# A change to a kernel

A Trainium2 kernel in raw Bass. Each change is traced through the code before it is run; then its result is given, and at the end why.

## The inputs

From the reference program:

~~~python
kernel_name = 'mk_xattn_ffn_d2_seqx_r8_8733a9'
~~~

The reference program's inputs, by name, type and shape:

~~~text
x: float32 [8, 128, 128]
ctx_1024: float32 [8, 128, 128]
L0_xattn_wqg: float32 [128]
L0_xattn_bqg: float32 [128]
L0_xattn_wkg: float32 [128]
L0_xattn_bkg: float32 [128]
L0_xattn_wvg: float32 [128]
L0_xattn_bvg: float32 [128]
L0_xattn_wql: float32 [128]
L0_xattn_bql: float32 [128]
L0_xattn_wkl: float32 [128]
L0_xattn_bkl: float32 [128]
L0_xattn_wvl: float32 [128]
L0_xattn_bvl: float32 [128]
L0_xattn_wp: float32 [128]
L0_xattn_bp: float32 [128]
L0_ffn_sim_matrix: float32 [128, 16]
L0_ffn_gates: float32 [16]
L0_ffn_q_proj: float32 [16, 128, 64]
L0_ffn_k_proj: float32 [16, 128, 64]
L0_ffn_v_proj: float32 [16, 128, 64]
L0_ffn_o_proj: float32 [16, 64, 128]
L1_xattn_Wk: float32 [128, 128]
L1_xattn_bk: float32 [128]
L1_xattn_Wq: float32 [128, 128]
L1_xattn_bq: float32 [128]
L1_xattn_Wc: float32 [128, 128]
L1_xattn_bc: float32 [128]
L1_ffn_Wg: float32 [128, 8]
L1_ffn_W1: float32 [8, 128, 176]
L1_ffn_W2: float32 [8, 128, 176]
L1_ffn_W3: float32 [8, 176, 128]
L1_ffn_Ws1: float32 [128, 352]
L1_ffn_Ws2: float32 [128, 352]
L1_ffn_Ws3: float32 [352, 128]
~~~

## The kernel

This version passes the check below. Parts that the changes do not touch are left out, as marked.

~~~python
import math
from contextlib import ExitStack
import concourse.bass as bass
from concourse import mybir
F32 = mybir.dt.float32
F32R = mybir.dt.float32r
BF16 = mybir.dt.bfloat16
I32 = mybir.dt.int32
ALU = mybir.AluOpType
ACT = mybir.ActivationFunctionType
AX = mybir.AxisListType
NB = 8
T = 128
C = 128
H0, D0 = 4, 32
E0, HD = 16, 64
H1, D1 = 16, 8
E1, HID = 8, 176
HS = 2 * HID
HALF = NB // 2
EPS = 1e-5
NEG = -1e30
RUP = HS + E1 * HID
NSHARED = HS // 128
NROUTED = E1 * HID // 128
NCH = NSHARED + NROUTED + 1
S0_SCALE = C ** -0.5
A_SCALE = HD ** -0.5
S1_SCALE = D1 ** -0.5
Q3 = 4 * NB + 3
F4 = Q3 + 4 * NB + 4
LAST = F4 + 2 * NCH + 4
ON_POOL = 2 * NCH - 1
WQG, BQG, WQL, BQL, WVG, BVG, WVL, BVL, WP = range(9)
R_BP, R_BC, R_BK, R_BQ = range(4)
def bc(ap, axis, n):
    a = ap.unsqueeze(axis)
    shape = list(a.shape)
    shape[axis] = n
    return a.to_broadcast(shape)
def diag(tile, start):
    a = tile.rearrange("p h c -> p (h c)")
    return bass.AP(a.tensor, a.offset + start, [list(a.ap[0]), [128 + D1, 8], [1, D1]])
def build(nc, x_d, ctx_d, ctxT_d, cols_d, rows_d, kv_d, wattn_d, wqkv_d, wo_d, wa_d, wb_d, wdn_d, wg_d, out_d):
    starts, ends = {}, {}
    with ExitStack() as ctx:
        def sb(name, shape, dt=F32):
            t = ctx.enter_context(nc.sbuf_tensor(name, shape, dt))
            ends[name] = nc.sbuf_base
            starts[name] = nc.sbuf_base - math.prod(shape[1:]) * mybir.dt.size(dt)
            return t
        def over(name, shape, dt, under, skip=0):
            at = starts[under] + skip
            assert at + math.prod(shape[1:]) * mybir.dt.size(dt) <= ends[under]
            return nc.alloc_sbuf_tensor_at(name, shape, dt, offset=at)
        def sem(name):
            return ctx.enter_context(nc.semaphore(name))
        xr = sb("xr", [T, NB, C])
        cx = sb("cx", [T, NB, C])
        cxT = sb("cxT", [C, NB * T])
        colsim = sb("colsim", [C, 9 + E0])
        cols, sim = colsim[:, 0:9], colsim[:, 9:9 + E0]
        rowv = sb("rowv", [128, 4 * C + E0])
        rows = rowv[:, 0:4 * C].rearrange("p (a c) -> p a c", c=C)
        gates = rowv[:, 4 * C:4 * C + E0]
        kv = sb("kv", [C, 4, D0])
        wattn = sb("wattn", [C, 3, C])
        wqkv = sb("wqkv", [C, E0, 3 * HD])
        wo = sb("wo", [2 * HD, E0 // 2, C])
        wa = sb("wa", [C, RUP])
        wb = sb("wb", [C, RUP])
        wdn = sb("wdn", [128, NCH, C])
        wg = sb("wg", [C, E1])
        ident = sb("ident", [128, 128])
        identb = sb("identb", [128, 128], BF16)
        ones = sb("ones", [128, 128])
        causal = sb("causal", [T, T])
        orderi = sb("orderi", [128, E0], I32)
        order = sb("order", [128, E0])
        wp2 = sb("wp2", [C, 1])
        part16 = sb("part16", [128, E0])
        part8 = sb("part8", [128, E1])
        hmask = sb("hmask", [128, 4])
        sel = sb("sel", [128, E0, 128], BF16)
        sel2 = sb("sel2", [128, E0 // 2, 2, HD], BF16)
        selw = sb("selw", [128, E1, HID], BF16)
        st = sb("st", [128, 4, NB, 6])
        mv = sb("mv", [128, 4, NB, 2])
        ve = sb("ve", [128, 4, NB])
        rstd = sb("rstd", [128, 4, NB])
        hn = sb("hn", [128, NB])
        rhn = sb("rhn", [128, NB])
        xna = sb("xna", [T, NB, C])
        xnb = sb("xnb", [T, NB, C])
# ... lines 95 to 147 left out
        gated, hid = ff[:, 0:2, :], ff[:, 2:4, :]
        outT = xna[:, :, :].rearrange("p b c -> p (b c)").rearrange("p (h n) -> p h n", h=2)
        x4hi = over("x4hi", [C, NB * T], F32R, "wqkv")
        x4lo = over("x4lo", [C, NB * T], F32R, "wqkv", 4 * NB * T)
# ... lines 152 to 154 left out
        wblo = over("wblo", [C, RUP], F32R, "wb")
        wdlo = over("wdlo", [128, NCH, C], F32R, "wdn")
        wparts_up = ks[:, :, :, :].rearrange("p b g t -> p (b g t)")
        wahi, wbhi = wparts_up[:, 0:RUP], wparts_up[:, RUP:2 * RUP]
        wdhi = km[:, :, :, :, :].rearrange("p a g j t -> p (a g j t)")[:, 0:NCH * C].rearrange("p (k c) -> p k c", c=C)
        hparts = qs[:, :, :, :].rearrange("p b g t -> p (b g t)").rearrange("p (k n) -> p k n", n=4 * T)
        hhi, hlo = hparts[:, 0:3, :], hparts[:, 3:6, :]
        PB = [ctx.enter_context(nc.psum_tensor(f"bank{i}", [128, 512], F32)) for i in range(8)]
        ld_x = [sem(f"ld_x{i}") for i in range(2)]
# ... lines 164 to 201 left out
        xn4_ready = sem("xn4_ready"); xn4T_ps = sem("xn4T_ps"); xn4T_ready = sem("xn4T_ready")
        rt_ps = sem("rt_ps"); rt_used = sem("rt_used"); rin_ready = sem("rin_ready"); rex_ready = sem("rex_ready")
        wparts_ready = sem("wparts_ready"); wT_ps = sem("wT_ps"); wT_ready = sem("wT_ready")
        up_ready = sem("up_ready"); gated_ready = sem("gated_ready"); prod_ready = sem("prod_ready")
        hid_ready = sem("hid_ready"); hhi_ready = sem("hhi_ready"); hlo_ready = sem("hlo_ready");
        x4hi_ready = sem("x4hi_ready"); x4lo_ready = sem("x4lo_ready")
        whi_ready = sem("whi_ready"); wlo_ready = sem("wlo_ready"); wdlo_ready = sem("wdlo_ready"); down_done = sem("down_done");
        out_ready = sem("out_ready"); stored = sem("stored")
        def bs(hf):
            return slice(HALF * hf, HALF * hf + HALF)
        def head_rows(h):
            return slice(D0 * h, D0 * h + D0)
        def chunk_rows(ch):
            return min(128, RUP - 128 * ch)
        def is_routed(k):
            return NSHARED <= k % NCH < NSHARED + NROUTED
        def n_routed(k):
            return NROUTED * (k // NCH) + min(max(k % NCH + 1 - NSHARED, 0), NROUTED)
        def routed_chunk(r):
            return (r - 1) // NROUTED * NCH + NSHARED + (r - 1) % NROUTED
        def tail(hf):
            return Q3 + 4 * (HALF * hf + HALF - 1) + 15
        def score_bank(u):
            return (0, 2, 7)[u % 3]
        def key_bank(hf):
            return 0 if hf else 5
        def turned_key_bank(b):
            return (6, 7, 5, 2, 3, 2, 0, 7)[b]
        def query_bank(b):
            return 7 if b < HALF else 6
        def pv_bank(b):
            return 4 if b % 2 == 0 else 5
        def router_bank(hf):
            return 5 if hf else 6
        def weights_in(hf):
            return tail(hf) + 9
        def b_read(eng, k):
            if is_routed(k):
                eng.wait_ge(prod_ready, n_routed(k))
            else:
                eng.wait_ge(hid_ready, k + 1)
        block = ctx.enter_context(nc.Block())
        @block.sync
        def _(sp):
            sp.dma_start(xr[:, bs(0), :], x_d[:, bs(0), :]).then_inc(ld_x[0], 16)
            sp.dma_start(colsim[:, :], cols_d).then_inc(ld_vec, 16)
            sp.dma_start(rowv[:, :], rows_d.partition_broadcast(128)).then_inc(ld_vec, 16)
            sp.dma_start(cx[:, bs(0), :], ctx_d[:, bs(0), :]).then_inc(ld_ctx[0], 16)
            sp.dma_start(xr[:, bs(1), :], x_d[:, bs(1), :]).then_inc(ld_x[1], 16)
            sp.dma_start(cx[:, bs(1), :], ctx_d[:, bs(1), :]).then_inc(ld_ctx[1], 16)
            sp.dma_start(cxT[:, :], ctxT_d).then_inc(ld_ctxT, 16)
            sp.dma_start(wattn[:, :, :], wattn_d).then_inc(ld_attn, 16)
            sp.dma_start(wqkv[:, :, :], wqkv_d).then_inc(ld_qkv, 16)
            sp.dma_start(wo[:, :, :], wo_d).then_inc(ld_o, 16)
            sp.dma_start(wa[:, :], wa_d).then_inc(ld_up, 16)
            sp.dma_start(wb[:, :], wb_d).then_inc(ld_up, 16)
            sp.dma_start(wg[:, :], wg_d).then_inc(ld_up, 16)
            full = RUP // 128
            sp.dma_start(wdn[:, 0:full, :], wdn_d[0:full * 128, :].rearrange("(k p) c -> p k c", p=128)).then_inc(ld_dn, 16)
            sp.dma_start(wdn[0:RUP - full * 128, full, :], wdn_d[full * 128:RUP, :]).then_inc(ld_dn, 16)
            for hf in range(2):
                sp.wait_ge(out_ready, hf + 1)
                sp.dma_start(out_d[:, 512 * hf:512 * hf + 512], outT[:, hf, :]).then_inc(stored, 16)
            sp.wait_ge(stored, 32)
        @block.gpsimd
        def _(pool):
            steps = [0]
            def link(ins):
                steps[0] += 1
                ins.then_inc(pool_step, 1)
                pool.wait_ge(pool_step, steps[0])
            link(nc.gpsimd.memset(ident[:, :], 0.0))
            nc.gpsimd.affine_select(out=ident[:, :], in_=ident[:, :], compare_op=ALU.not_equal, fill=1.0, base=0,
                                    pattern=[[-1, 128]], channel_multiplier=1).then_inc(c_id, 1)
            nc.gpsimd.memset(m16[:, :], -0.5).then_inc(c_pool, 1)
            nc.gpsimd.iota(orderi[:, :], [[-1, E0]], base=E0, channel_multiplier=0).then_inc(c_pool, 1)
            def power(dst, src, signal):
                nc.gpsimd.tensor_tensor(dst, src, m16[:, 0:src.shape[1]], ALU.pow).then_inc(signal, 1)
            def rstd_of(n, k, b0, b1):
                pool.wait_ge(ve_ready, n)
                power(rstd[:, k, b0:b1], ve[:, k, b0:b1], rstd_ready)
            pool.wait_ge(c_pool, 2)
            rstd_of(1, 0, 0, HALF)
            rstd_of(2, 0, HALF, NB)
            nc.gpsimd.memset(ex[:, :, :], 0.0).then_inc(zeroed, 1)
            pool.wait_ge(ld_vec, 16 * 6)
            def add_bp(hf):
                pool.wait_ge(xn1_ready, hf + 1)
                nc.gpsimd.tensor_tensor(xr[:, bs(hf), :], xr[:, bs(hf), :], bc(rows[:, R_BP, :], 1, HALF), ALU.add).then_inc(xbp_ready, 1)
            def low_keys(hf):
                pool.wait_ge(khi_ready, hf + 1)
                nc.gpsimd.tensor_tensor(ksp[:, :, 1:4:2, :], bc(kf[:, hf, :].rearrange("p (g c) -> p g c", c=32), 2, 2),
                                        ksp[:, :, 0:4:2, :], ALU.subtract).then_inc(ksp_ready, 1)
            add_bp(0)
            nc.gpsimd.memset(parts[:, :, :], 0.0).then_inc(zeroed, 1)
            link(nc.gpsimd.memset(causal[:, :], 0.0))
            nc.gpsimd.affine_select(out=causal[:, :], in_=causal[:, :], compare_op=ALU.is_ge, fill=NEG, base=0,
                                    pattern=[[-1, T]], channel_multiplier=1).then_inc(c_pool, 1)
            add_bp(1)
            low_keys(0)
            pool.wait_ge(ssq_ready, 1)
            power(sim2[:, :], sim2[:, :], simr_ready)
            for hf in range(2):
                rstd_of(3 + hf, 1, HALF * hf, HALF * hf + HALF)
                pool.wait_ge(hn_ready, hf + 1)
                power(rhn[:, bs(hf)], hn[:, bs(hf)], rhn_ready)
                if hf == 0:
                    low_keys(1)
            pool.wait_ge(ksT_ps, NB)
            nc.gpsimd.memset(wparts[:, :, :], 0.0).then_inc(zeroed, 1)
            link(nc.gpsimd.memset(vm[:, :, :, :], 0.0))
            for p in range(2):
                for g in range(2):
                    ins = nc.gpsimd.memset(diag(vm[:, p, 8 * g:8 * g + 8, :], 64), 1.0)
            link(ins)
            def fill_vm(b):
                if b >= 2:
                    pool.wait_ge(pv_done, 4 * (b - 1))
                for g in range(2):
                    ins = nc.gpsimd.tensor_copy(diag(vm[:, b % 2, 8 * g:8 * g + 8, :], 0),
                                                cx[:, b, 64 * g:64 * g + 64].rearrange("p (h i) -> p h i", i=D1))
                ins.then_inc(vm_ready, 1)
            def mask_k(b):
                pool.wait_ge(ks_ready, b + 1)
                if b >= 2:
                    pool.wait_ge(s3_ready, 4 * (b - 1))
                for g in range(4):
                    ins = nc.gpsimd.tensor_tensor(km[:, b % 2, g, :, :], bc(ks[:, b, g, :].bitcast(F32), 1, 4),
                                                  bc(hmask[:, :], 2, T), ALU.mult)
                ins.then_inc(km_ready, 1)
            def add_bc(b):
                pool.wait_ge(xn3_ready, b + 1)
                nc.gpsimd.tensor_tensor(xr[:, b, :], xr[:, b, :], rows[:, R_BC, :], ALU.add).then_inc(xbc_ready, 1)
# ... lines 335 to 345 left out
            def low_part(dst, src, hi):
                return nc.gpsimd.tensor_tensor(dst, src, hi.bitcast(F32), ALU.subtract)
            def split_x4(hf):
                cols4 = slice(512 * hf, 512 * hf + 512)
                pool.wait_ge(x4hi_ready, hf + 1)
                low_part(x4lo[:, cols4], xn4T[:, cols4], x4hi[:, cols4]).then_inc(x4lo_ready, 1)
            def split_up(ch):
                c = slice(128 * ch, 128 * ch + chunk_rows(ch))
                pool.wait_ge(whi_ready, ch + 1)
                low_part(walo[:, c], wa[:, c], wahi[:, c])
                low_part(wblo[:, c], wb[:, c], wbhi[:, c]).then_inc(wlo_ready, 1)
            def split_hidden(k):
                n = chunk_rows(k % NCH)
                pool.wait_ge(hhi_ready, k + 1)
                if k >= 3:
                    pool.wait_ge(down_done, k - 2)
                low_part(hlo[0:n, k % 3, :], hid[0:n, k % 2, :], hhi[0:n, k % 3, :]).then_inc(hlo_ready, 1)
            for s in range(Q3, LAST):
                for b in range(NB):
# ... lines 365 to 370 left out
                for hf in range(2):
                    if s == tail(hf):
                        split_x4(hf)
                if 0 <= s - F4 + 3 < NCH:
                    split_up(s - F4 + 3)
                if 0 <= s - F4 - 1 < ON_POOL:
                    split_hidden(s - F4 - 1)
        @block.scalar
        def _(act):
# ... lines 380 to 383 left out
            act.wait_ge(ld_ctxT, 16)
            for v, (w, b) in enumerate(((WVG, BVG), (WVL, BVL))):
                nc.scalar.activation(vT[:, v, :], cxT[:, :], ACT.Identity, bias=cols[:, b:b + 1],
                                     scale=cols[:, w:w + 1]).then_inc(vT_ready, 1)
            def exp_channels(hf):
                act.wait_ge(sc_ready, hf + 1)
                nc.scalar.activation(sc2[:, hf, :, :, :], sc[:, hf, :, :, :], ACT.Exp, scale=S0_SCALE).then_inc(sce_ready, 1)
            def take_xn2T(hf):
                act.wait_ge(xn2T_ps, hf + 1)
                nc.scalar.activation(xn2T[:, bs(hf), :].rearrange("p b t -> p (b t)"), PB[6 + hf][:, :], ACT.Copy).then_inc(xn2T_ready, 1)
            def gate_exp(hf):
                act.wait_ge(gin_ready, hf + 1)
                nc.scalar.activation(gex[:, 0:HALF, :], gin[:, 0:HALF, :], ACT.Exp).then_inc(gex_ready, 1)
            def take_rwT(hf):
                act.wait_ge(rwT_ps, hf + 1)
                nc.scalar.activation(rwT[:, bs(hf), :].rearrange("p b t -> p (b t)"), PB[7 if hf else 3][:, 0:256].bitcast(BF16), ACT.Copy).then_inc(rwT_ready, 1)
            def high_keys(hf):
                act.wait_ge(kf_ready, hf + 1)
                if hf == 1:
                    act.wait_ge(ksT_ps, HALF)
                nc.scalar.activation(ksp[:, :, 0:4:2, :].bitcast(F32R), bc(kf[:, hf, :].rearrange("p (g c) -> p g c", c=32), 2, 2),
                                     ACT.Copy).then_inc(khi_ready, 1)
            def take_ks(b):
                act.wait_ge(ksT_ps, b + 1)
                nc.scalar.activation(ks[:, b, :, :].rearrange("p g t -> p (g t)"), PB[turned_key_bank(b)][:, :], ACT.Copy).then_inc(ks_ready, 1)
            exp_channels(0)
            act.wait_ge(c_part, 1)
            nc.scalar.activation(identb[:, :], ident[:, :], ACT.Copy)
            high_keys(0)
            nc.scalar.activation(sel[:, :, :], bc(part16[:, :], 2, 128), ACT.Copy).then_inc(c_sel, 1)
            exp_channels(1)
            for b in range(HALF):
                take_ks(b)
            take_xn2T(0)
            nc.scalar.activation(sel2[:, :, :, :].rearrange("p r j d -> p (r j) d"), bc(part16[:, :], 2, HD), ACT.Copy)
            nc.scalar.activation(selw[:, :, :], bc(part8[:, :], 2, HID), ACT.Copy).then_inc(c_sel, 1)
            high_keys(1)
            take_ks(4)
# ... lines 422 to 426 left out
            def take_qkv(b):
                act.wait_ge(qkv_done, 4 * b + 4)
                if b >= 2:
                    act.wait_ge(aT_ps, b - 1)
                bank = PB[0 if b % 2 == 0 else 2]
                nc.scalar.activation(qk[:, b % 2, :], bank[:, 0:2 * HD], ACT.Copy)
                nc.scalar.activation(v2[:, b % 2, :, :], bc(bank[:, 2 * HD:3 * HD], 1, 2), ACT.Copy).then_inc(qk_ready, 1)
            def take_qkT(b):
                act.wait_ge(qkT_ps, b + 1)
                if b >= 2:
                    act.wait_ge(s2_ps, b - 1)
                nc.scalar.activation(qkT[:, b % 2, :, :].rearrange("p a t -> p (a t)"), PB[1][0:HD, 0:2 * T], ACT.Copy).then_inc(qkT_ready, 1)
            def exp2(b):
                act.wait_ge(s2_ready, b + 1)
                act.wait_ge(nmx_ready, b + 1)
                if b >= 2:
                    act.wait_ge(pT2_ps, b - 1)
                nc.scalar.activation(pn[:, b % 2, :], s2[:, b % 2, :], ACT.Exp, bias=nmx2[:, b:b + 1], scale=A_SCALE,
                                     accum_out=den2[:, b:b + 1]).then_inc(p2_ready, 1)
            def take_pT(b):
                act.wait_ge(pT2_ps, b + 1)
                if b >= 2:
                    act.wait_ge(aT_ps, b - 1)
                nc.scalar.activation(pT2[:, b % 2, :], PB[3][:, 0:T], ACT.Copy).then_inc(pT2_ready, 1)
            def take_aT(b):
                act.wait_ge(aT_ps, b + 1)
                if b >= 2:
                    act.wait_ge(mix_ready, 2 * (b - 1))
                nc.scalar.activation(aT[:, b % 2, :], PB[3][:, 0:T], ACT.Copy).then_inc(aT_ready, 1)
            def take_xn3T(b):
                act.wait_ge(xn3T_ps, b + 1)
                if b >= 1:
                    act.wait_ge(qp_ready, b)
                nc.scalar.activation(xn3T[:, :], PB[query_bank(b)][:, 0:T], ACT.Copy).then_inc(xn3T_ready, 1)
            def take_qs(b):
                act.wait_ge(qsT_ps, b + 1)
                nc.scalar.activation(qs[:, b, :, :].rearrange("p g t -> p (g t)"), PB[query_bank(b)][:, :], ACT.Copy).then_inc(qs_ready, 1)
            def exp3(u):
                act.wait_ge(mx3_ready, u + 1)
                if u >= 4:
                    act.wait_ge(exT_ps, u - 3)
                for j in range(4):
                    last = nc.scalar.activation(ex[:, u % 4, T * j:T * j + T], PB[score_bank(u)][:, T * j:T * j + T],
                                                ACT.Exp, bias=mx3[:, u % 8, j:j + 1])
                last.then_inc(ex_ready, 1)
            def take_exT(v):
                act.wait_ge(exT_ps, v + 1)
                if v >= 4:
                    act.wait_ge(pv_done, v - 3)
                nc.scalar.activation(exT[:, v % 4, :], PB[1 if v % 2 == 0 else 3][:, :], ACT.Copy).then_inc(exT_ready, 1)
            def take_xn4T(hf):
                act.wait_ge(xn4T_ps, hf + 1)
                nc.scalar.activation(xn4T[:, 512 * hf:512 * hf + 512], PB[router_bank(hf)][:, :], ACT.Copy).then_inc(xn4T_ready, 1)
                act.wait_ge(xn4T_ready, hf + 1)
                nc.scalar.activation(x4hi[:, 512 * hf:512 * hf + 512], xn4T[:, 512 * hf:512 * hf + 512], ACT.Copy).then_inc(x4hi_ready, 1)
            def high_weights(ch):
                n = chunk_rows(ch)
                c = slice(128 * ch, 128 * ch + n)
                if ch == 0:
                    act.wait_ge(ld_up, 48)
                    act.wait_ge(ld_dn, 32)
                    act.wait_ge(km_ready, NB)
                    act.wait_ge(s3_ready, 4 * NB)
                nc.scalar.activation(wahi[:, c], wa[:, c], ACT.Copy)
                nc.scalar.activation(wbhi[:, c], wb[:, c], ACT.Copy)
                nc.scalar.activation(wdhi[0:n, ch, :], wdn[0:n, ch, :], ACT.Copy).then_inc(whi_ready, 1)
            def high_hidden(k):
                n = chunk_rows(k % NCH)
                act.wait_ge(hid_ready, k + 1)
                if k >= 3:
                    act.wait_ge(down_done, k - 2)
                nc.scalar.activation(hhi[0:n, k % 3, :], hid[0:n, k % 2, :], ACT.Copy).then_inc(hhi_ready, 1)
            def router_exp(hf):
                act.wait_ge(rin_ready, hf + 1)
                nc.scalar.activation(gex[:, 0:HALF, 0:E1], gin[:, 0:HALF, 0:E1], ACT.Exp).then_inc(rex_ready, 1)
            def take_wT(hf):
                act.wait_ge(wT_ps, hf + 1)
                nc.scalar.activation(wT[:, 512 * hf:512 * hf + 512], PB[router_bank(hf)][:, 0:256].bitcast(BF16), ACT.Copy).then_inc(wT_ready, 1)
            def silu(k):
                act.wait_ge(up_ready, k + 1)
                if k >= 2:
                    b_read(act, k - 2)
                n = chunk_rows(k % NCH)
                nc.scalar.activation(gated[0:n, k % 2, :], PB[0 if k % 2 == 0 else 2][0:n, :], ACT.Silu).then_inc(gated_ready, 1)
            for s in range(LAST):
                if s == 2:
                    take_xn2T(1)
                if s == 12:
                    take_rwT(1)
                for b in range(NB):
                    if s == 4 * b + 4:
                        take_qkv(b)
                    if s == 4 * b + 5:
                        take_qkT(b)
                    if s == 4 * b + 7:
                        exp2(b)
                    if s == 4 * b + 9:
                        take_pT(b)
                    if s == 4 * b + 10:
                        take_aT(b)
                    if s == 4 * b + 16:
                        take_xn3T(b)
                    if s == 4 * b + 19:
                        take_qs(b)
                if s == 8:
                    gate_exp(1)
                if 0 <= s - Q3 - 3 < 4 * NB:
                    take_exT(s - Q3 - 3)
                if 0 <= s - Q3 < 4 * NB:
                    exp3(s - Q3)
                for hf in range(2):
                    if s == tail(hf):
                        take_xn4T(hf)
                    if s == tail(hf) + 5:
                        router_exp(hf)
                    if s == weights_in(hf):
                        take_wT(hf)
                if 0 <= s - F4 + 3 < NCH:
                    high_weights(s - F4 + 3)
                if 0 <= s - F4 < 2 * NCH:
                    silu(s - F4)
                if 0 <= s - F4 - 1 < 2 * NCH:
                    high_hidden(s - F4 - 1)
        @block.vector
        def _(dve):
            steps = [0]
            def link(ins):
                steps[0] += 1
                ins.then_inc(dve_step, 1)
                dve.wait_ge(dve_step, steps[0])
            V = nc.vector
            def stats(k, b0, b1):
                for b in range(b0, b1):
                    ins = V.bn_stats(st[:, k, b, :], xr[:, b, :])
                link(ins)
                for b in range(b0, b1):
                    ins = V.bn_aggr(mv[:, k, b, :], st[:, k, b, :])
                link(ins)
                V.tensor_scalar(ve[:, k, b0:b1], mv[:, k, b0:b1, 1], EPS, None, ALU.add).then_inc(ve_ready, 1)
            def normalise(dst, k, b0, b1, n, signal):
                dve.wait_ge(rstd_ready, n)
                for b in range(b0, b1):
                    ins = V.tensor_scalar(dst[:, b, :], xr[:, b, :], mv[:, k, b, 0:1], rstd[:, k, b:b + 1],
                                          ALU.subtract, ALU.mult)
                ins.then_inc(signal, 1)
            def greatest(l, vi, e, n):
                link(V.tensor_reduce(gv[:, vi, 0:n], l, AX.X, ALU.max))
                link(V.tensor_tensor(ga[:, 0:n, 0:e], l, bc(gv[:, vi, 0:n], 2, e), ALU.is_equal))
            def earliest(f, vi, e, n):
                link(V.tensor_tensor(ga[:, 0:n, 0:e], ga[:, 0:n, 0:e], bc(order[:, E0 - e:E0], 1, n), ALU.mult))
                link(V.tensor_reduce(gv[:, vi, 0:n], ga[:, 0:n, 0:e], AX.X, ALU.max))
                link(V.tensor_tensor(f, ga[:, 0:n, 0:e], bc(gv[:, vi, 0:n], 2, e), ALU.is_equal))
# ... lines 579 to 590 left out
            def weigh(e, n, mask):
                p = rw[:, 0:n, 0:e]
                link(V.tensor_tensor(p, gex[:, 0:n, 0:e], mask, ALU.mult))
                link(V.tensor_reduce(gv[:, 4, 0:n], p, AX.X, ALU.add))
                link(V.reciprocal(gv[:, 5, 0:n], gv[:, 4, 0:n]))
                link(V.tensor_tensor(p, p, bc(gv[:, 5, 0:n], 2, e), ALU.mult))
            def three_parts(e, n, into, b0):
                p = rw[:, 0:n, 0:e]
                for j in range(3):
                    part = into[:, b0:b0 + n, j * e:j * e + e]
                    ins = V.tensor_copy(part, p)
                    if j < 2:
                        link(ins)
                        link(V.tensor_tensor(p, p, part, ALU.subtract))
                return ins
# ... lines 606 to 622 left out
            def key_terms(hf):
# ... lines 624 to 631 left out
                link(ins)
                for v, q in enumerate((BQG, BQL)):
                    V.tensor_scalar(kw[:, hf, v, :, :], kw[:, hf, v, :, :], cols[:, q:q + 1], None, ALU.mult)
            def channel_scores(hf):
# ... lines 636 to 645 left out
                link(V.tensor_tensor(sc[:, hf, :, :, :], sc[:, hf, :, :, :], sc2[:, hf, :, :, :], ALU.add))
                for v, q in enumerate((WQG, WQL)):
                    ins = V.scalar_tensor_tensor(out=sc[:, hf, v, :, :], in0=sc[:, hf, v, :, :], scalar=cols[:, q:q + 1],
                                                 in1=kw[:, hf, v, :, :], op0=ALU.mult, op1=ALU.add)
# ... lines 650 to 653 left out
            def key_bias(hf):
                dve.wait_ge(kp_ready, hf + 1)
                V.tensor_tensor(kf[:, hf, :].rearrange("p (b c) -> p b c", c=C), PB[key_bank(hf)][:, :].rearrange("p (b c) -> p b c", c=C),
                                        bc(rows[:, R_BK, :], 1, HALF), ALU.add).then_inc(kf_ready, 1)
            def channel_softmax(hf):
                w = sc[:, hf, :, :, :].rearrange("p v i e -> p (v i) e")
                e = sc2[:, hf, :, :, :].rearrange("p v i e -> p (v i) e")
                dve.wait_ge(zeroed, 1)
                dve.wait_ge(sce_ready, hf + 1)
                link(V.tensor_reduce(cs[:, hf, :], e, AX.X, ALU.add))
                link(V.reciprocal(cs[:, hf, :], cs[:, hf, :]))
                link(V.scalar_tensor_tensor(out=w, in0=e, scalar=wp2[:, 0:1], in1=bc(cs[:, hf, :], 2, D0), op0=ALU.mult, op1=ALU.mult))
            def turn_heads(hf):
                w = sc[:, hf, :, :, :].rearrange("p v i e -> p (v i) e")
                for h in range(H0):
                    r = head_rows(h)
                    ins = V.transpose(bd[r, hf, :, :, r].rearrange("p v i e -> p (v i) e"), w[r, :, :])
                ins.then_inc(bd_ready, 1)
            def after_channels(hf):
                dve.wait_ge(att_ready, hf + 1)
                dve.wait_ge(xbp_ready, hf + 1)
                x = xr[:, bs(hf), :].rearrange("p b c -> p (b c)")
                V.tensor_tensor(x, x, PB[4 + hf][:, :], ALU.add).then_inc(x1_ready, 1)
                dve.wait_ge(x1_ready, hf + 1)
                stats(1, HALF * hf, HALF * hf + HALF)
            def norms(hf):
                n = hn[:, bs(hf)]
                link(V.tensor_tensor(n, rstd[:, 1, bs(hf)], rstd[:, 1, bs(hf)], ALU.mult))
                link(V.scalar_tensor_tensor(out=n, in0=n, scalar=float(C), in1=mv[:, 1, bs(hf), 1], op0=ALU.mult, op1=ALU.mult))
                V.tensor_scalar(n, n, 1e-24, None, ALU.max).then_inc(hn_ready, 1)
# ... lines 684 to 734 left out
            def scale_hidden(i):
                b, q = i // 4, i % 4
                dve.wait_ge(rb_ready, i + 1)
                if i >= 8:
                    dve.wait_ge(qkv_done, i - 7)
                V.tensor_tensor(hm[:, b % 2, 4 * q:4 * q + 4, :], bc(xn2T[:, b, :], 1, 4),
                                PB[4 if i % 2 == 0 else 6][:, :].rearrange("p (e t) -> p e t", e=4), ALU.mult).then_inc(hm_ready, 1)
            def split(src, dst, hi, lo):
                s4 = bc(src[:, :].rearrange("p (g c) -> p g c", g=4), 2, 2)
                link(V.tensor_copy(dst[:, :, hi, :].bitcast(F32R), s4))
                return V.tensor_tensor(dst[:, :, lo, :], s4, dst[:, :, hi, :], ALU.subtract)
            def split_q(b):
                dve.wait_ge(qp_ready, b + 1)
                if b >= 1:
                    dve.wait_ge(qsT_ps, b)
                link(V.scalar_tensor_tensor(out=qf[:, :], in0=PB[query_bank(b)][:, 0:C], scalar=S1_SCALE, in1=rows[:, R_BQ, :],
                                            op0=ALU.mult, op1=ALU.add))
                split(qf, qsp, slice(0, 2), slice(2, 4)).then_inc(qsp_ready, 1)
            def softmax2_max(b):
                dve.wait_ge(s2_ps, b + 1)
                V.tensor_tensor_reduce(s2[:, b % 2, :], PB[1][:, 0:T], causal[:, :], 1.0, NEG, ALU.add, ALU.max,
                                       mx2[:, b:b + 1]).then_inc(s2_ready, 1)
                dve.wait_ge(s2_ready, b + 1)
                V.tensor_scalar(nmx2[:, b:b + 1], mx2[:, b:b + 1], -A_SCALE, None, ALU.mult).then_inc(nmx_ready, 1)
            def softmax2_norm(b):
                dve.wait_ge(p2_ready, b + 1)
                link(V.reciprocal(rden2[:, b:b + 1], den2[:, b:b + 1]))
                V.tensor_scalar(pn[:, b % 2, :], pn[:, b % 2, :], rden2[:, b:b + 1], None, ALU.mult).then_inc(pn_ready, 1)
            def mix(b, i):
                dve.wait_ge(mixw_ready, 2 * b + i + 1)
                dve.wait_ge(aT_ready, b + 1)
                if b >= 1:
                    dve.wait_ge(o_ready, b)
                V.tensor_tensor(mixT[:, 4 * i:4 * i + 4, :], bc(aT[:, b % 2, :], 1, 4),
                                PB[5][:, :].rearrange("p (r t) -> p r t", r=4), ALU.mult).then_inc(mix_ready, 1)
            def after_mixture(b):
                dve.wait_ge(o_ready, b + 1)
                V.tensor_tensor(xr[:, b, :], xr[:, b, :], PB[5][:, 0:C], ALU.add).then_inc(x2_ready, 1)
                dve.wait_ge(x2_ready, b + 1)
                stats(2, b, b + 1)
            def softmax3(u):
                b, g = u // 4, u % 4
                bank = PB[score_bank(u)][:, :].rearrange("p (j k) -> p j k", j=4)
                dve.wait_ge(s3_ready, u + 1)
                V.tensor_reduce(mx3[:, u % 8, :], bank, AX.X, ALU.max, negate=True).then_inc(mx3_ready, 1)
            def divide(b):
                dve.wait_ge(pv_done, 4 * b + 4)
                bank = PB[pv_bank(b)][:, 0:2 * T]
                link(V.reciprocal(ry[:, :, :].rearrange("p g t -> p (g t)"), bank[64:128, :]))
                if b >= 2:
                    dve.wait_ge(c_ready, b - 1)
                for g in range(2):
                    ins = V.tensor_tensor(yT[64 * g:64 * g + 64, b % 2, :], ry[:, g, :], bank[0:64, T * g:T * g + T], ALU.mult)
                ins.then_inc(yT_ready, 1)
            def after_attention(b):
                dve.wait_ge(c_ready, b + 1)
                dve.wait_ge(xbc_ready, b + 1)
                V.tensor_tensor(xr[:, b, :], xr[:, b, :], PB[pv_bank(b)][:, 0:C], ALU.add).then_inc(x3_ready, 1)
                dve.wait_ge(x3_ready, b + 1)
                stats(3, b, b + 1)
            def route(hf, step):
                if step == 0:
                    dve.wait_ge(rt_ps, hf + 1)
                    V.tensor_copy(lg[:, 0:HALF, 0:E1], PB[router_bank(hf)][:, 0:HALF * E1].rearrange("p (b e) -> p b e", e=E1)).then_inc(rt_used, 1)
                    dve.wait_ge(rt_used, hf + 1)
                two_best(E1, HALF, step)
                if step == 3:
                    V.tensor_tensor(gin[:, 0:HALF, 0:E1], lg[:, 0:HALF, 0:E1], bc(gv[:, 0, 0:HALF], 2, E1), ALU.subtract).then_inc(rin_ready, 1)
            def route_weights(hf, step):
                if step == 0:
                    dve.wait_ge(rex_ready, hf + 1)
                    weigh(E1, HALF, f1[:, 0:HALF, 0:E1])
                if step == 1:
                    dve.wait_ge(zeroed, 3)
                    three_parts(E1, HALF, wparts, HALF * hf).then_inc(wparts_ready, 1)
            def hidden(k):
                ch = k % NCH
                n = chunk_rows(ch)
                bank = PB[7 if k % 2 == 0 else 1][0:n, :]
                dve.wait_ge(gated_ready, k + 1)
                if k >= 2:
                    dve.wait_ge(hlo_ready, k - 1)
                if not is_routed(k):
                    V.tensor_tensor(hid[0:n, k % 2, :], gated[0:n, k % 2, :], bank, ALU.mult).then_inc(hid_ready, 1)
                    return
                V.tensor_tensor(hid[:, k % 2, :], gated[:, k % 2, :], bank, ALU.mult).then_inc(prod_ready, 1)
                dve.wait_ge(prod_ready, n_routed(k))
                V.tensor_tensor(hid[:, k % 2, :], hid[:, k % 2, :], PB[3 if n_routed(k) % 2 == 1 else 4][:, :], ALU.mult).then_inc(hid_ready, 1)
            def low_down(ch):
                n = chunk_rows(ch)
                dve.wait_ge(whi_ready, ch + 1)
                V.tensor_tensor(wdlo[0:n, ch, :], wdn[0:n, ch, :], wdhi[0:n, ch, :].bitcast(F32), ALU.subtract).then_inc(wdlo_ready, 1)
            def low_hidden(k):
                n = chunk_rows(k % NCH)
                dve.wait_ge(hhi_ready, k + 1)
                dve.wait_ge(down_done, k - 2)
                dve.wait_ge(hlo_ready, k)
                V.tensor_tensor(hlo[0:n, k % 3, :], hid[0:n, k % 2, :], hhi[0:n, k % 3, :].bitcast(F32), ALU.subtract).then_inc(hlo_ready, 1)
            def result(hf):
                dve.wait_ge(down_done, NCH * (hf + 1))
                V.tensor_copy(outT[:, hf, :], PB[5 if hf else 6][:, :]).then_inc(out_ready, 1)
            scale_hidden(0)
            scale_hidden(1)
            dve.wait_ge(c_pool, 3)
            for s in range(LAST):
                for b in range(NB):
                    if s == 4 * b + 7:
                        softmax2_max(b)
                    if s == 4 * b + 8:
                        softmax2_norm(b)
                    if s == 4 * b + 11:
                        mix(b, 0)
                    if s == 4 * b + 12:
                        mix(b, 1)
                    if s == 4 * b + 14:
                        after_mixture(b)
                    if s == 4 * b + 15:
                        normalise(xna, 2, b, b + 1, 5 + b, xn3_ready)
                    if s == 4 * b + 18:
                        split_q(b)
                if s == 0:
                    after_channels(1)
                if s == 1:
                    normalise(xnb, 1, HALF, NB, 4, xn2_ready)
                    norms(1)
                if 4 <= s < 9:
                    gate(1, s - 4)
                if 9 <= s < 11:
                    gate(1, s - 4)
                if s + 2 < 4 * NB:
                    scale_hidden(s + 2)
                if 0 <= s - Q3 < 4 * NB:
                    softmax3(s - Q3)
                for b in range(NB):
                    if s == Q3 + 4 * b + 8:
                        divide(b)
                    if s == Q3 + 4 * b + 11:
                        after_attention(b)
                    if s == Q3 + 4 * b + 13:
                        normalise(xnb, 3, b, b + 1, 5 + NB + b, xn4_ready)
                for hf in range(2):
                    if 0 <= s - tail(hf) - 1 < 4:
                        route(hf, s - tail(hf) - 1)
                    if 0 <= s - tail(hf) - 6 < 2:
                        route_weights(hf, s - tail(hf) - 6)
                if 0 <= s - F4 + 2 < NCH:
                    low_down(s - F4 + 2)
                if 0 <= s - F4 < 2 * NCH:
                    hidden(s - F4)
                if ON_POOL <= s - F4 - 1 < 2 * NCH:
                    low_hidden(s - F4 - 1)
                if s - F4 in (NCH + 3, 2 * NCH + 3):
                    result(0 if s - F4 == NCH + 3 else 1)
        @block.tensor
        def _(pe):
            mm = nc.tensor.matmul
            tr = nc.tensor.transpose
            pe.wait_ge(c_ones, 1)
            def sum_keys(hf):
                pe.wait_ge(ld_ctx[hf], 16)
                for i in range(HALF):
                    b = HALF * hf + i
                    for h in range(H0):
                        r = head_rows(h)
                        last = mm(PB[1 + 2 * hf][r, D0 * i:D0 * i + D0], ones[:, 0:D0], cx[:, b, r], start=True, stop=True)
                last.then_inc(k1_ready, 1)
            def sum_queries(hf):
                pe.wait_ge(xn1_ready, hf + 1)
                for i in range(HALF):
                    b = HALF * hf + i
                    for h in range(H0):
                        r = head_rows(h)
                        mm(PB[2 * hf][r, D0 * i:D0 * i + D0], xna[:, b, r], cx[:, b, r], start=True, stop=True)
                        last = mm(PB[2 * hf][r, HALF * D0 + i:HALF * D0 + i + 1], xna[:, b, r], ones[:, 0:1], start=True, stop=True)
                last.then_inc(s_ready, 1)
            sum_keys(0)
            sum_queries(0)
            sum_keys(1)
            pe.wait_ge(sim2_ready, 1)
            mm(PB[7][:, 0:E0], ones[:, :], sim2[:, :], start=True, stop=True).then_inc(simsum_ready, 1)
            def project_keys(hf):
                if hf == 0:
                    pe.wait_ge(ld_attn, 16)
                    pe.wait_ge(ld_ctxT, 16)
                else:
                    pe.wait_ge(s_used, 1)
                for i in range(HALF):
                    b = HALF * hf + i
                    last = mm(PB[key_bank(hf)][:, C * i:C * i + C], cxT[:, T * b:T * b + T], wattn[:, 0, :], start=True, stop=True)
                last.then_inc(kp_ready, 1)
            def turn_keys(b):
                before = (None, (ssq_ready, 1), (kf_ready, 1), (s_used, 2), (k1_used, 2), (ks_ready, 4), (kf_ready, 2), (ks_ready, 2))[b]
                if before:
                    pe.wait_ge(*before)
                pe.wait_ge(ksp_ready, b // HALF + 1)
                for g in range(4):
                    last = tr(PB[turned_key_bank(b)][:, T * g:T * g + T],
                              ksp[:, 4 * (b % HALF) + g, :, :].rearrange("p a c -> p (a c)"), ident[:, :])
                last.then_inc(ksT_ps, 1)
            project_keys(0)
            sum_queries(1)
            def attend_channels(hf):
                pe.wait_ge(bd_ready, hf + 1)
                if hf == 1:
                    pe.wait_ge(ks_ready, 3)
                for i in range(HALF):
                    b = HALF * hf + i
                    for v in range(2):
                        last = mm(PB[4 + hf][:, C * i:C * i + C], vT[:, v, T * b:T * b + T], bd[:, hf, v, i, :],
                                  start=(v == 0), stop=(v == 1))
                last.then_inc(att_ready, 1)
            def turn_x2(hf):
                pe.wait_ge(ks_ready, NB if hf else 1)
                pe.wait_ge(xn2_ready, hf + 1)
                for i in range(HALF):
                    last = tr(PB[6 + hf][:, T * i:T * i + T], xnb[:, HALF * hf + i, :], ident[:, :])
                last.then_inc(xn2T_ps, 1)
            def gate_logits(hf):
                pe.wait_ge(x1_ready, 2) if hf else pe.wait_ge(k1_used, 1)
                pe.wait_ge(xn2T_ready, hf + 1)
                for i in range(HALF):
                    last = mm(PB[5 if hf else 1][:, E0 * i:E0 * i + E0], xn2T[:, HALF * hf + i, :], simn[:, :], start=True, stop=True)
                last.then_inc(lg_ps, 1)
            def turn_rw(hf):
                pe.wait_ge(xn2T_ready, 2) if hf else pe.wait_ge(ks_ready, 5)
                pe.wait_ge(parts_ready, hf + 1)
                for i in range(HALF):
                    last = tr(PB[7 if hf else 3][:, 0:256].bitcast(BF16)[:, T * i:T * i + T], parts[:, HALF * hf + i, :], identb[:, :])
                last.then_inc(rwT_ps, 1)
# ... lines 964 to 1003 left out
            def turn_qk(b):
                pe.wait_ge(s2_ready, b) if b >= 1 else pe.wait_ge(lg_used, 1)
                pe.wait_ge(qk_ready, b + 1)
                tr(PB[1][0:HD, 0:T], qk[:, b % 2, 0:HD], ident[:, :])
                tr(PB[1][0:HD, T:2 * T], qk[:, b % 2, HD:2 * HD], ident[:, :]).then_inc(qkT_ps, 1)
            def scores2(b):
                pe.wait_ge(qkT_ready, b + 1)
                mm(PB[1][:, 0:T], qkT[:, b % 2, 0, :], qkT[:, b % 2, 1, :], start=True, stop=True).then_inc(s2_ps, 1)
            def turn_p(b):
                pe.wait_ge(aT_ready, b) if b >= 1 else pe.wait_ge(rwT_ready, 1)
                pe.wait_ge(pn_ready, b + 1)
                tr(PB[3][:, 0:T], pn[:, b % 2, :], ident[:, :]).then_inc(pT2_ps, 1)
            def attend2(b):
                pe.wait_ge(pT2_ready, b + 1)
                mm(PB[3][:, 0:T], v2[:, b % 2, :, :].rearrange("p j d -> p (j d)"), pT2[:, b % 2, :], start=True, stop=True).then_inc(aT_ps, 1)
# ... lines 1019 to 1028 left out
            def project_o(b):
                if b == 0:
                    pe.wait_ge(ld_o, 16)
                pe.wait_ge(mix_ready, 2 * b + 2)
                for r in range(E0 // 2):
                    last = mm(PB[5][:, 0:C], mixT[:, r, :], wo[:, r, :], start=(r == 0), stop=(r == E0 // 2 - 1))
                last.then_inc(o_ready, 1)
# ... lines 1036 to 1044 left out
            def project_q(b):
                pe.wait_ge(xn3T_ready, b + 1)
                mm(PB[query_bank(b)][:, 0:C], xn3T[:, :], wattn[:, 1, :], start=True, stop=True).then_inc(qp_ready, 1)
            def turn_q(b):
                pe.wait_ge(qsp_ready, b + 1)
                for g in range(4):
                    last = tr(PB[query_bank(b)][:, T * g:T * g + T], qsp[:, g, :, :].rearrange("p a c -> p (a c)"), ident[:, :])
                last.then_inc(qsT_ps, 1)
# ... lines 1053 to 1089 left out
                    last = mm(PB[pv_bank(b)][:, T * (g // 2):T * (g // 2) + T], vm[:, b % 2, h, :], exT[:, w % 4, T * j:T * j + T],
                              start=(h % 8 == 0), stop=(h % 8 == 7))
                last.then_inc(pv_done, 1)
            def project_c(b):
                pe.wait_ge(yT_ready, b + 1)
                mm(PB[pv_bank(b)][:, 0:C], yT[:, b % 2, :], wattn[:, 2, :], start=True, stop=True).then_inc(c_ready, 1)
            def turn_x4(hf):
                pe.wait_ge(x3_ready, NB) if hf else pe.wait_ge(qs_ready, NB)
                pe.wait_ge(xn4_ready, HALF * hf + HALF)
                for i in range(HALF):
                    last = tr(PB[router_bank(hf)][:, T * i:T * i + T], xnb[:, HALF * hf + i, :], ident[:, :])
                last.then_inc(xn4T_ps, 1)
            def router(hf):
                pe.wait_ge(xn4T_ready, hf + 1)
                if hf == 0:
                    pe.wait_ge(ld_up, 48)
                for i in range(HALF):
                    b = HALF * hf + i
                    last = mm(PB[router_bank(hf)][:, E1 * i:E1 * i + E1], xn4T[:, T * b:T * b + T], wg[:, :], start=True, stop=True)
                last.then_inc(rt_ps, 1)
            def turn_w(hf):
                pe.wait_ge(rt_used, hf + 1)
                pe.wait_ge(wparts_ready, hf + 1)
                for i in range(HALF):
                    last = tr(PB[router_bank(hf)][:, 0:256].bitcast(BF16)[:, T * i:T * i + T], wparts[:, HALF * hf + i, :], identb[:, :])
                last.then_inc(wT_ps, 1)
            def up(k):
                hf, ch = k // NCH, k % NCH
                n = chunk_rows(ch)
                c0 = 128 * ch
                cols4 = slice(512 * hf, 512 * hf + 512)
                def three(bank, hi, lo):
                    for j, (w, x) in enumerate(((hi, x4hi), (hi, x4lo), (lo, x4hi))):
                        last = mm(bank[0:n, :], w[:, c0:c0 + n], x[:, cols4], start=(j == 0), stop=(j == 2))
                    return last
                if k < 2:
                    pe.wait_ge(ex_ready, 4 * NB)
                    if k == 1:
                        pe.wait_ge(exT_ready, 4 * NB)
                else:
                    pe.wait_ge(gated_ready, k - 1)
                    b_read(pe, k - 2)
                pe.wait_ge(x4lo_ready, hf + 1)
                if hf == 0:
                    pe.wait_ge(wlo_ready, ch + 1)
                three(PB[0 if k % 2 == 0 else 2], wahi, walo)
                last = three(PB[7 if k % 2 == 0 else 1], wbhi, wblo)
                if is_routed(k):
                    r = n_routed(k)
                    if r == 2:
                        pe.wait_ge(x3_ready, NB - 1)
                    if r >= 3:
                        pe.wait_ge(hid_ready, routed_chunk(r - 2) + 1)
                    pe.wait_ge(wT_ready, hf + 1)
                    last = mm(PB[3 if r % 2 == 1 else 4][:, :], selw[:, :, :].rearrange("p e j -> p (e j)")[:, c0 - 128 * NSHARED:c0 - 128 * NSHARED + 128],
                              wT[:, 512 * hf:512 * hf + 512], start=True, stop=True)
                last.then_inc(up_ready, 1)
            def down(k):
                hf, ch = k // NCH, k % NCH
                n = chunk_rows(ch)
                bank = PB[5 if hf else 6]
                pe.wait_ge(hlo_ready, k + 1)
                if ch == 0:
                    pe.wait_ge(wT_ready, hf + 1)
                if hf == 0:
                    pe.wait_ge(wdlo_ready, ch + 1)
                for j, (w, h) in enumerate(((wdhi, hhi), (wdhi, hlo), (wdlo, hhi))):
                    last = mm(bank[:, :], w[0:n, ch, :], h[0:n, k % 3, :], start=(ch == 0 and j == 0), stop=(ch == NCH - 1 and j == 2))
                last.then_inc(down_done, 1)
                if ch == 0:
                    pe.wait_ge(x3_ready, HALF * (hf + 1))
                    for i in range(HALF):
                        mm(bank[:, T * i:T * i + T], xr[:, HALF * hf + i, :], ident[:, :], start=False, stop=False)
            spread(0)
            spread(1)
            for s in range(LAST):
                if s == 2:
                    turn_x2(1)
                if s == 3:
                    gate_logits(1)
                if s == 12:
                    turn_rw(1)
                if s < Q3:
                    for b in range(NB):
                        if s == 4 * b + 5:
                            turn_qk(b)
                        if s == 4 * b + 6:
                            scores2(b)
                        if s == 4 * b + 9:
                            turn_p(b)
                        if s == 4 * b + 10:
                            attend2(b)
                        if s == 4 * b + 11:
                            spread_pairs(b, 0)
                        if s == 4 * b + 12:
                            spread_pairs(b, 1)
                        if s == 4 * b + 13:
                            project_o(b)
                        if s == 4 * b + 16:
                            turn_x3(b)
                        if s == 4 * b + 17:
                            project_q(b)
                        if s == 4 * b + 19:
                            turn_q(b)
                if s >= Q3:
                    for b in range(NB):
                        if s == 4 * b + 5:
                            turn_qk(b)
                        if s == 4 * b + 6:
                            scores2(b)
                        if s == 4 * b + 9:
                            turn_p(b)
                        if s == 4 * b + 10:
                            attend2(b)
                        if s == 4 * b + 11:
                            spread_pairs(b, 0)
                        if s == 4 * b + 12:
                            spread_pairs(b, 1)
                        if s == 4 * b + 13:
                            project_o(b)
                        if s == 4 * b + 16:
                            turn_x3(b)
                        if s == 4 * b + 17:
                            project_q(b)
                        if s == 4 * b + 19:
                            turn_q(b)
                if s + 2 < 4 * NB:
                    spread(s + 2)
# ... lines 1218 to 1228 left out
                for hf in range(2):
# ... lines 1230 to 1233 left out
                    if s == weights_in(hf):
                        turn_w(hf)
                if 0 <= s - F4 < 2 * NCH:
                    up(s - F4)
                if 0 <= s - F4 - 3 < 2 * NCH:
                    down(s - F4 - 3)
def kernel(**inputs):
    import numpy as np
# ... lines 1242 to 1265 left out
    for name, v in laid.items():
        v = np.ascontiguousarray(v)
        arrays[f"{name}_dram"] = v
        args.append(nc.dram_tensor(f"{name}_dram", v.shape, mybir.dt.from_np(v.dtype), kind="ExternalInput").ap())
    out = nc.dram_tensor("out_dram", (C, NB * T), F32, kind="ExternalOutput").ap()
# ... lines 1271 to 1274 left out
~~~

## The check

Each version is built for the chip and then run in the instruction-level simulator with its race detector on. The run must end, and the outputs must be finite and agree with the reference within bounds. A version can fail by a data race, a semaphore race, a deadlock, NaN or inf, wrong values, a read of memory that it has not written, or a refusal by the build. The simulator fills memory that was never written with NaN and refuses most reads of bytes that still belong to an earlier tile.

## Change 1, to the kernel above

~~~diff
--- before.py
+++ after.py
@@ -30,7 +30,7 @@
 Q3 = 4 * NB + 3
 F4 = Q3 + 4 * NB + 4
 LAST = F4 + 2 * NCH + 4
-ON_POOL = 2 * NCH - 1
+ON_POOL = 2 * NCH - 2
 WQG, BQG, WQL, BQL, WVG, BVG, WVL, BVL, WP = range(9)
 R_BP, R_BC, R_BK, R_BQ = range(4)
 def bc(ap, axis, n):
@@ -508,7 +508,12 @@
                     b_read(act, k - 2)
                 n = chunk_rows(k % NCH)
                 nc.scalar.activation(gated[0:n, k % 2, :], PB[0 if k % 2 == 0 else 2][0:n, :], ACT.Silu).then_inc(gated_ready, 1)
+            def result(hf):
+                act.wait_ge(down_done, NCH * (hf + 1))
+                nc.scalar.activation(outT[:, hf, :], PB[5 if hf else 6][:, :], ACT.Copy).then_inc(out_ready, 1)
             for s in range(LAST):
+                if s - F4 in (NCH + 3, 2 * NCH + 3):
+                    result(0 if s - F4 == NCH + 3 else 1)
                 if s == 2:
                     take_xn2T(1)
                 if s == 12:
@@ -830,9 +835,6 @@
                 dve.wait_ge(down_done, k - 2)
                 dve.wait_ge(hlo_ready, k)
                 V.tensor_tensor(hlo[0:n, k % 3, :], hid[0:n, k % 2, :], hhi[0:n, k % 3, :].bitcast(F32), ALU.subtract).then_inc(hlo_ready, 1)
-            def result(hf):
-                dve.wait_ge(down_done, NCH * (hf + 1))
-                V.tensor_copy(outT[:, hf, :], PB[5 if hf else 6][:, :]).then_inc(out_ready, 1)
             scale_hidden(0)
             scale_hidden(1)
             dve.wait_ge(c_pool, 3)
@@ -883,8 +885,6 @@
                     hidden(s - F4)
                 if ON_POOL <= s - F4 - 1 < 2 * NCH:
                     low_hidden(s - F4 - 1)
-                if s - F4 in (NCH + 3, 2 * NCH + 3):
-                    result(0 if s - F4 == NCH + 3 else 1)
         @block.tensor
         def _(pe):
             mm = nc.tensor.matmul
@@ -1148,12 +1148,14 @@
                 hf, ch = k // NCH, k % NCH
                 n = chunk_rows(ch)
                 bank = PB[5 if hf else 6]
-                pe.wait_ge(hlo_ready, k + 1)
+                pe.wait_ge(hhi_ready, k + 1)
                 if ch == 0:
                     pe.wait_ge(wT_ready, hf + 1)
                 if hf == 0:
                     pe.wait_ge(wdlo_ready, ch + 1)
-                for j, (w, h) in enumerate(((wdhi, hhi), (wdhi, hlo), (wdlo, hhi))):
+                for j, (w, h) in enumerate(((wdhi, hhi), (wdlo, hhi), (wdhi, hlo))):
+                    if j == 2:
+                        pe.wait_ge(hlo_ready, k + 1)
                     last = mm(bank[:, :], w[0:n, ch, :], h[0:n, k % 3, :], start=(ch == 0 and j == 0), stop=(ch == NCH - 1 and j == 2))
                 last.then_inc(down_done, 1)
                 if ch == 0:
~~~

### Trace

1. The diff, in order.
   - `ON_POOL` goes from 2*NCH-1 to 2*NCH-2. This alters who computes `hlo` for one k (SBUF `hid`, `hhi`, `hlo`; semaphore `hlo_ready`).
   - `result(hf)` is added to the scalar queue at the top of iterations F4+NCH+3 and F4+2*NCH+3. It reads PB[6] then PB[5], writes `outT` (in `xna`), waits `down_done` and increments `out_ready`.
   - The vector `result` and its two calls go.
   - `down` first waits `hhi_ready`. The `wdlo`×`hhi` product moves to second, and `hlo_ready` is waited before the third.

2. Numbers. HS=352, RUP=1760, NSHARED=2, NROUTED=11, NCH=14; chunk 13 has 96 rows. ON_POOL goes from 27 to 26. LAST=F4+32, so s=F4+17 and s=F4+31 are both reached.

3. Is each `hlo` made exactly once? Pool has `0 <= s - F4 - 1 < ON_POOL`, so k=0..25. Vector has `ON_POOL <= s - F4 - 1 < 2 * NCH`, so k=26 and 27. Every k is covered.

4. Can `hlo_ready` be met by the wrong increment? `low_hidden(26)` waits `hlo_ready` 26, which needs all 26 Pool increments, then makes 27. `low_hidden(27)` waits 27 and makes 28. Vector increments therefore never overtake Pool's, and each of PE's waits at k+1 names one producer.

5. Does k=26 on vector stall behind its neighbour? At s=F4+27 vector runs `hidden(27)` first, then `low_hidden(26)`. `hidden(27)` waits `hlo_ready` 26 (Pool's k=25) and `gated_ready` 28. silu(27) needs up(27), and up(27) needs gated 26 plus `b_read` of 25, a routed chunk: `prod_ready` 22. PE issues up(27) before down(24), so nothing there needs hlo 26. The order can proceed.

6. Slot reuse for k=26: hlo slot 26%3=2 was last written by Pool at k=23 and read by down(23). `dve.wait_ge(down_done, k - 2)` is 24, which includes down(23), itself issued after `hlo_ready` 24. The read of `hid[:,0]` follows hidden(26) through `hhi_ready` 27, whose scalar copy waited `hid_ready` 27. Write-after-write and read-after-write are both covered.

7. Could result(0) on scalar deadlock? It waits `down_done` 14 before silu(17). down(13) is issued on PE at s=F4+16, after turn_w(1) and up(16). up(16) is routed (r=12), and needs gated 15, hid 15, hid 12 and `wT_ready` 2. take_wT(1) is at tail(1)+9 = Q3+52 = F4+16 on scalar, one iteration before result(0). Its feeders are router_exp(1) at F4+12 and route_weights at F4+13 and F4+14. down(13) itself needs hhi 14, issued at s=F4+14, and Pool's hlo 14, which needs `down_done` 11. No link needs scalar work placed after result(0).

8. result(1) at F4+31 waits `down_done` 28. down(27) is at PE's s=F4+30; high_hidden(27) was at F4+28 and low_hidden(27) at F4+28 on vector. It ends.

9. PSUM: do scalar and another engine meet in a bank? result(0) reads PB[6]. After down(13) PE writes 0, 2, 7, 1, 3, 4 and 5, with down(14) in PB[5]. PE's identity matmuls after down(0) precede down(13), and the Trainium skill's TensorE page says matmuls complete in program order, so `down_done` 14 covers them. Vector reads 7, 1, 3 and 4. No shared bank × quadrant remains.

10. `outT` lies over `xna`. Printed vector writes there are `normalise(xna, 2, ...)`, signalled by `xn3_ready`; the reader turn_x3 is left out, but take_xn3T and project_q lead through PE to `down_done`. Overlays among the left-out allocations cannot be judged here. Scalar may read PSUM and write SBUF in fp32, so the copy is legal. `sp.wait_ge(out_ready, hf + 1)` still gets its two increments, both from scalar.

11. `down`, reordered. Products one and two read `hhi` under `hhi_ready` k+1. `wdhi` and `wdlo` are covered by `wdlo_ready`, since low_down waited `whi_ready`; for hf=1 PE already met them. Product three waits `hlo_ready`. For k=0, start stays on j=0 in PB[6] after `wT_ready` 1; for k=14, in PB[5] after `wT_ready` 2. stop is j=2 at chunk 13, and `down_done` follows j=2, so slot frees still cover both `hhi` and `hlo`. Only the fp32 add order changes.

12. Weighing: every printed ordering holds. The riskiest new access is scalar's read of PB[6] with its write to `outT`, closed by `act.wait_ge(down_done, NCH * (hf + 1))`; next is vector's `hlo` for k=26, closed by `down_done` 24. The forecast is a pass.

Verdict before the run: it passes the check (chance of passing: 92 in 100).

### Result

The version passed the check.

## Why change 1 passed

A near version failed with a data race:

~~~text
PsumBankConflict: PSUM bank conflict (core 0): Activation READ(bank5) and the earlier DVE READ(bank5) both use PSUM bank 5, partitions 0-31, and nothing orders them: the earlier instruction is DVE instruction #539 and engine Activation is only synchronized with DVE instructions through #538.
Prior Instruction I-2203 : DVE TensorCopy wait:S[down_done]>=28 out=[dt.float32@xna_set+512:[[1024, 128], [1, 256]]] in=[dt.float32@bank5_set:[[512, 128], [1, 256]]]  update:S[out_ready]++1
[cut]
~~~

From that version to this one:

~~~diff
--- before.py
+++ after.py
@@ -261,5 +261,5 @@
             sp.dma_start(wdn[0:RUP - full * 128, full, :], wdn_d[full * 128:RUP, :]).then_inc(ld_dn, 16)
             for hf in range(2):
-                sp.wait_ge(out_ready, 2 * (hf + 1))
+                sp.wait_ge(out_ready, hf + 1)
                 sp.dma_start(out_d[:, 512 * hf:512 * hf + 512], outT[:, hf, :]).then_inc(stored, 16)
             sp.wait_ge(stored, 32)
@@ -511,5 +511,5 @@
             def result(hf):
                 act.wait_ge(down_done, NCH * (hf + 1))
-                nc.scalar.activation(outT[:, hf, 2 * T:4 * T], PB[5 if hf else 6][:, 2 * T:4 * T], ACT.Copy).then_inc(out_ready, 1)
+                nc.scalar.activation(outT[:, hf, :], PB[5 if hf else 6][:, :], ACT.Copy).then_inc(out_ready, 1)
             for s in range(LAST):
                 if s - F4 in (NCH + 3, 2 * NCH + 3):
@@ -836,7 +836,4 @@
                 dve.wait_ge(hlo_ready, k)
                 V.tensor_tensor(hlo[0:n, k % 3, :], hid[0:n, k % 2, :], hhi[0:n, k % 3, :].bitcast(F32), ALU.subtract).then_inc(hlo_ready, 1)
-            def result(hf):
-                dve.wait_ge(down_done, NCH * (hf + 1))
-                V.tensor_copy(outT[:, hf, 0:2 * T], PB[5 if hf else 6][:, 0:2 * T]).then_inc(out_ready, 1)
             scale_hidden(0)
             scale_hidden(1)
@@ -889,6 +886,4 @@
                 if ON_POOL <= s - F4 - 1 < 2 * NCH:
                     low_hidden(s - F4 - 1)
-                if s - F4 in (NCH + 3, 2 * NCH + 3):
-                    result(0 if s - F4 == NCH + 3 else 1)
         @block.tensor
         def _(pe):
~~~

The version holds because evacuation of each result bank has one engine. Scalar's `result` reads the whole of `PB[5 if hf else 6]` behind `act.wait_ge(down_done, NCH * (hf + 1))`, and `down_done` is raised by the last of `down`'s three matmuls. So all 14 chunks of a half have landed before the read, and PE does not touch that bank again after it.

The near version kept the same wait but split the copy: vector took columns `0:2 * T`, scalar `2 * T:4 * T`. In half 1 both waited only on `down_done`, so nothing ordered one after the other. The message names bank 5, "DVE TensorCopy wait:S[down_done]>=28" and an Activation READ. The columns are disjoint and both accesses are reads, yet they conflict. The rule is on the Trainium skill's PSUM page: two engines in one bank and 32-partition quadrant at once raise `PSUM_COLLISION`, reads against reads and disjoint columns included. The message applies the same rule.

With one reader, one `out_ready` increment per half remains, so `sp.wait_ge(out_ready, hf + 1)` matches it. Chip behaviour is not run; the pass covers the simulator only.

The trace in hindsight. The forecast was right. Step 9 decided it: scalar is the only engine left in the result bank, after `down_done`. Its closing words list vector in 7, 1, 3 and 4, which is right for `hidden`.

Step 5 is false in one number: `b_read` of 25 waits for `prod_ready` 21, not 22, since `n_routed(25)` is 11 + 10. The order it argues for still stands. Step 7 holds: it counts hhi 14, issued on scalar at F4+14, ahead of result(0).

Step 10 rests on left-out lines for the overlays and for `turn_x3`. The result settles that doubt for the simulator, along with the `hlo` handover at k=26.

To carry over. When PSUM evacuation moves or is shared between scalar and vector, check that no two engines can be in one bank and quadrant unordered, even as readers of disjoint columns.
